# A change to a kernel

A Trainium2 kernel in raw Bass. Each change is traced through the code before it is run; then its result is given, and at the end why.

## The inputs

The reference program's inputs, by name, type and shape:

~~~text
L0_attn_x: float32 [16, 256, 128]
L0_attn_A_log: float32 [128, 16]
L0_attn_D_param: float32 [128]
L0_attn_W_bc: float32 [128, 32]
L0_attn_W_dt: float32 [128, 64]
L0_attn_W_dtproj: float32 [64, 128]
L0_attn_b_dtproj: float32 [128]
L0_ffn_gate_w: float32 [8, 128]
L0_ffn_w1: float32 [8, 128, 512]
L0_ffn_b1: float32 [8, 512]
L0_ffn_w2: float32 [8, 512, 128]
L0_ffn_b2: float32 [8, 128]
L1_attn_W_Q: float32 [128, 128]
L1_attn_W_K: float32 [128, 128]
L1_attn_W_V: float32 [128, 128]
L1_ffn_gamma: float32 [128]
L1_ffn_beta: float32 [128]
L1_ffn_Wg: float32 [8, 128]
L1_ffn_bg: float32 [8]
L1_ffn_W1: float32 [8, 512, 128]
L1_ffn_b1: float32 [8, 512]
L1_ffn_W2: float32 [8, 128, 512]
L1_ffn_b2: float32 [8, 128]
~~~

## The kernel

This version passes the check below. Parts that the changes do not touch are left out, as marked.

~~~python
from contextlib import ExitStack
import concourse.bass as bass
from concourse import mybir
ALU = mybir.AluOpType
ACT = mybir.ActivationFunctionType
AX_X = mybir.AxisListType.X
F32, F16, BF16 = mybir.dt.float32, mybir.dt.float16, mybir.dt.bfloat16
I32, U32 = mybir.dt.int32, mybir.dt.uint32
P = 128
SEQ, SLEN, D = 16, 256, 128
NTOK = SEQ * SLEN
TILES = NTOK // P
GROUPS = 8
TG = TILES // GROUPS
GC = TG * P
NS = 16
RANK = 64
NE = 8
HID = 512
HC = HID // P
HEADS, HD = 16, 8
LN_EPS = 1e-5
TOP_EPS = (1e-9, 1e-8)
BLOCKS = 72
TICKS = ((0, 7, 10, 11, 11, 11, 11, 11), (9,) * GROUPS)
LATE = 6
WINDOW = 4
CR = 4
PR = 4
SUMLAG = 3
FETCHED = 3
LEADS = (5, 9, 13)
BPG = 9
QKV = 2
VALUES = 6
EXPS = 7
DRAIN = 7
BACK = 4
FR = 3
DOWN = 4
XIN = 4
XR = 8
RR = 4
AHEAD = 4
PAIRS = 2 * TILES
CHUNK = 8
CHUNKS = PAIRS // CHUNK
POOL_HIGH = (1, 4, 6)
assert BLOCKS >= 2 * TILES + NE - 1 and all(sum(t) == BLOCKS for t in TICKS) and BLOCKS % XR == 0 and XR % 2 == 0 and BLOCKS % RR == 0
CLOSE = sum(TICKS[0][:-1]) + NS
class Steps:
    def __init__(self, eng, sem):
        self.eng, self.sem, self.n = eng, sem, 0
    def done(self, ins):
        ins.then_inc(self.sem, 1)
        self.n += 1
    def wait(self):
        self.eng.wait_ge(self.sem, self.n)
    def seq(self, ins):
        self.done(ins)
        self.wait()
def build(nc, a, out):
    ctx = ExitStack()
    with ctx:
        def sb(name, shape, dt=F32):
            return ctx.enter_context(nc.sbuf_tensor(name, shape, dt))
        def ps(name, shape, dt=F32):
            return ctx.enter_context(nc.psum_tensor(name, shape, dt))
        def sem(name):
            return ctx.enter_context(nc.semaphore(name))
        def dram(name, shape, dt):
            return nc.dram_tensor(name, shape, dt, kind="Internal").ap()
        rows_dram = [dram(f"rows{l}", [NTOK, 2 * D], F16) for l in range(2)]
        NRES = 2 * NTOK
# ... lines 75 to 92 left out
        xrT = sb("xrT", [P, 2, 4 * D], F16)
        arena = sb("arena", [P, 9 * HID // 2])
        res = sb("res", [P, RR, D])
# ... lines 96 to 113 left out
        cols = sb("cols", [P, 2 + NS])
        avec = sb("avec", [P, NS])
# ... lines 116 to 131 left out
        pb = ps("pb", [P, 4, GC])
# ... lines 133 to 136 left out
        s_small, s_first = sem("s_small"), sem("s_first")
# ... lines 138 to 146 left out
        s_row = [sem(f"s_row{i}") for i in range(XR)]
        s_sent = [sem(f"s_sent{i}") for i in range(RR)]
# ... lines 149 to 154 left out
        s_aexp = sem("s_aexp")
        s_avec = sem("s_avec")
# ... lines 157 to 172 left out
        s_bb = sem("s_bb")
        s_cT = sem("s_cT")
# ... lines 175 to 185 left out
        s_l1, s_gelu = sem("s_l1"), sem("s_gelu")
        s_l2, s_res = sem("s_l2"), sem("s_res")
# ... lines 188 to 198 left out
        starts = decay[:, :, :].rearrange("p n (s t) -> p n s t", t=SLEN)[:, :, :, 0:1]
        count_i, row_i = arena[:, 0:P].bitcast(I32), arena[:, P:P + 1].bitcast(I32)
        at_f = mask[:, :].bitcast(F32).rearrange("p (k q) -> p k q", k=2)
        var2, rstd2, tmp2 = (stats[:, :, :].rearrange("p t c -> p (t c)")[:, i * TILES:(i + 1) * TILES] for i in range(3))
        empty = stats[:, :, :].rearrange("p t c -> p (t c)")[:, 0:BLOCKS]
        hid_f = arena[:, 0:FR * HID].rearrange("p (r c) -> p r c", r=FR)
        hid = arena[:, 0:2 * HID].rearrange("p (r c) -> p r c", r=2)
        low_one = arena[:, 0:CHUNK * P].bitcast(BF16).rearrange("p (r i c) -> p r i c", r=2, c=P)
        high_one, high_row = (arena[:, 2 * HID + k * CHUNK * BLOCKS:2 * HID + (k + 1) * CHUNK * BLOCKS].bitcast(BF16)
                              .rearrange("p (r i c) -> p r i c", r=2, c=BLOCKS) for k in range(2))
        tmp_a, tmp_b = (arena[:, 2 * HID + k * GC:2 * HID + (k + 1) * GC] for k in range(2))
        yT = work[:, 7, :]
        q_of = (work[:, 0, :], work[:, 7, :])
        work_all = work[:, :, :].rearrange("p a c -> p (a c)")
        xn = work_all.rearrange("p (t c) -> p t c", c=D)
        x_all = x[:, :, :].rearrange("p t c -> p (t c)")
        xf = big[:, :].rearrange("p (t c) -> p t c", t=TILES)
        logits_all = logits[:, :, :].rearrange("p t k -> p (t k)")
        product = decay_all.rearrange("p (k t c) -> p k t c", k=2, t=TG)
        py = pb[:, 3, :]
        c_stage = xrow[:, :, :].rearrange("p r c -> p (r c)").bitcast(F32).rearrange("p (k c) -> p k c", k=2)
        SMALL = 12
        FIRST = 10
        PART = TILES // XIN
        def group(g):
            return bass.ds(g * GC, GC)
        def tile(g, t):
            return bass.ds(g * GC + t * P, P)
        def col(i):
            return bass.ds(i, 1)
        def ticks_of(l, g):
            return range(sum(TICKS[l][:g]), sum(TICKS[l][:g + 1]))
        def inverted_at(c):
            return 3 + 2 * c
        def po_of(l, b):
            return pb[:, 3, 0:D] if l == 1 and b % 2 else po[:, 0:D]
        def turned(par):
            return ph[:, 0, :] if par else py
        def logs(g):
            return tmp_b if g % 2 else tmp_a
        def results(l, i):
            return big[:, i * GC:(i + 1) * GC] if l else decay[:, i, :]
        def highs(e, c):
            for i in range(CHUNK):
                q = c * CHUNK + i
                ins = e.tensor_scalar(high_one[:, c % 2, i, :], count_h[:, 0:BLOCKS], at_f[:, 1, q:q + 1],
                                      float(P * (q + 1)), ALU.is_equal, ALU.mult)
            return ins
        def block_at(tick, lag):
            b = tick - lag
            return b if 0 <= b < BLOCKS else None
        def c_row(at):
            return c_ring[:, at % CR - 2, :] if at % CR >= 2 else work[:, at % CR, :]
        def leads(at):
            return at >= NS and at % NS in LEADS
        def follows(at):
            return leads(at - 2)
        def alone(at):
            return not leads(at) and not follows(at)
        def summed(at):
            return not follows(at)
        def upto(kind, at):
            return sum(kind(i) for i in range(at + 1))
        def product_row(at):
            return work[:, 2 + at % PR, :]
        def tick_at(g, n):
            if g == GROUPS - 1:
                return CLOSE - NS + n
            first = LATE if g == 1 else 0
            here = ticks_of(0, g)
            for i, tick in enumerate(here):
                if n == first + (2 * i + 1) * (NS - first) // (2 * len(here)):
                    return tick
            return None
        def experts_of(e):
            values = {}
            def of(b):
                if b not in values:
                    values[b] = e.value_load(eid[0:1, col(b)], min_val=0, max_val=NE - 1)
                return values[b]
            return of
        @block.sync
        def _(e):
# ... lines 282 to 295 left out
            def experts(i):
                l, n = i // NE, i % NE
                if i >= 8:
                    e.wait_ge(s_wlo, i - 7)
                e.dma_start(stage[:, i % 8, 0:HID], a[f"w1_{l}"][n]).then_inc(s_stage[i % 8], 16)
            for i in range(8):
                experts(i)
            def second(l):
                for n in range(0, NE, 2):
                    at = (l * NE + n) * HID
                    e.dma_start(w2f[:, at:at + 2 * HID].rearrange("p (n h) -> p n h", n=2),
                                a[f"w2_{l}"][n:n + 2].rearrange("n p h -> p n h")).then_inc(s_w2, 16)
# ... lines 308 to 311 left out
            for l in range(2):
                for g in range(GROUPS):
# ... lines 314 to 316 left out
                    if l == 0:
                        e.wait_ge(s_cT, g + 1)
                        e.dma_start(c_dram[:, group(g)], c_stage[112:128, g % 2, :]).then_inc(s_cst[g % 2], 16)
                        experts(8 + g)
                for k in range(2):
                    e.wait_ge(s_rout[k], 16 * (GROUPS // 2) * (l + 1))
                if l == 0:
# ... lines 324 to 327 left out
                    for g in range(GROUPS):
                        for n in range(NS):
                            at = g * NS + n
                            if at >= CR and leads(at - CR):
                                e.wait_ge(s_lead, upto(leads, at - CR))
                            elif at >= CR and follows(at - CR):
                                e.wait_ge(s_second, upto(follows, at - CR))
                            elif at >= CR:
                                e.wait_ge(s_prod, upto(alone, at - CR))
                            e.dma_start(c_row(at), c_dram[n:n + 1, group(g)].to_broadcast([P, GC]))\
                                .then_inc(s_c[at % CR], 16)
                for r in range(RR):
                    e.wait_ge(s_sent[r], 16 * (l + 1) * (BLOCKS // RR))
                if l == 0:
                    e.wait_ge(s_att, GROUPS + 1)
                for turn_ in range(0, GROUPS // BACK):
                    for q in range(BACK):
                        g = turn_ * BACK + q
                        e.wait_ge(s_x1, g + (1 + l * GROUPS))
                        for k in range(2):
                            e.dma_start(results(l, 2 * q + k).rearrange("p (t c) -> p t c", t=TG),
                                        res_dram[l][bass.ds(g * GC + k * NTOK, GC), :].rearrange(
                                            "(t p) c -> p t c", p=P)).then_inc(s_back[q], 16)
        @block.gpsimd
        def _(e):
# ... lines 353 to 381 left out
            def rows_low(l, g):
                e.wait_ge(s_rhi, l * GROUPS + g + 1)
                hi, lo = (rows[:, g % 2, :, k * D:(k + 1) * D] for k in range(2))
                e.tensor_tensor(lo, (xf if l else xn)[:, g * TG:(g + 1) * TG, :], hi, ALU.subtract).then_inc(s_rlo, 1)
            for i in range(2 * NE):
                if i % 2 == 0:
                    rows_low(0, i // 2)
                e.wait_ge(s_whi, i + 1)
                sl = slice(i * HID, (i + 1) * HID)
                e.tensor_tensor(w1l[:, sl], stage[:, i % 8, 0:HID], w1h[:, sl], ALU.subtract).then_inc(s_wlo, 1)
            e.wait_ge(s_wlo, 2 * NE)
            e.memset(starts, 0.0).then_inc(s_zero, 1)
            for l in range(2):
# ... lines 395 to 402 left out
                def indices_in(l):
                    for k in range(2):
                        e.wait_ge(s_rout[k], 16 * (GROUPS // 2) * (l + 1))
                    e.wait_ge(s_idx, l + 1)
                def fetch(b):
                    at = l * BLOCKS + b
                    if at >= XR:
                        e.wait_ge(s_xr, (at - XR) // 2 + 1)
                    e.indirect_dma_start(xrow[:, b % XR, :], None, rows_dram[l],
                                         bass.IndirectOffsetOnAxis(row_of[:, b:b + 1], 0)).then_inc(s_row[b % XR], 16)
                def send(b):
                    e.wait_ge(s_res, l * BLOCKS + b + 1)
                    e.indirect_dma_start(res_dram[l], bass.IndirectOffsetOnAxis(pair_of[:, b:b + 1], 0),
                                         res[:, b % RR, :], None, bounds_check=NRES - 1,
                                         oob_is_err=False).then_inc(s_sent[b % RR], 16)
                def blocks_tick(tick):
                    if tick + AHEAD < BLOCKS:
                        fetch(tick + AHEAD)
                    if (b := block_at(tick, DOWN + 2)) is not None:
                        send(b)
                def weigh(at):
                    e.wait_ge(s_c[at % CR], 16 * (at // CR + 1))
                    e.wait_ge(s_scan, at + 1 + NS)
                    e.tensor_tensor(product_row(at), product_row(at), c_row(at), ALU.mult).then_inc(s_prod, 1)
                for at in range(NS, GROUPS * NS) if l == 0 else ():
                    if at == NS + FETCHED:
                        indices_in(0)
# ... lines 430 to 442 left out
        def _(e):
# ... lines 444 to 449 left out
            for dst, src in first:
                e.dma_start(dst, src).then_inc(s_first, 16)
            def rstd_of(n, tiles):
                e.wait_ge(s_var, n)
                e.activation(rstd[:, tiles], vare[:, tiles], ACT.Sqrt).then_inc(s_rstd, 1)
            def weight(l, g):
                q = g % BACK
                e.wait_ge(s_topw, l + 1)
                e.wait_ge(s_back[q], g // BACK * 32 + (32 + l * (32 * GROUPS // BACK)))
                for t in range(TG):
                    at = results(l, 2 * q + 1)[:, t * D:(t + 1) * D]
                    ins = e.activation(at, at, ACT.Identity, scale=topw[:, 1, col(g * TG + t)])
                ins.then_inc(s_scl, 1)
            def gate_exp(n):
                e.wait_ge(s_expin, n)
                e.activation(logits_all, logits_all, ACT.Exp).then_inc(s_expout, 1)
            rstd_of(1, slice(0, PART))
            e.wait_ge(s_wt, 1)
# ... lines 468 to 470 left out
            def channels_out(g):
                e.wait_ge(s_xnT, g + 1)
                e.copy(xT[:, group(g)], py).then_inc(s_xT, 1)
            def c_out(g):
                e.wait_ge(s_parts, g + 1)
                e.wait_ge(s_bc, g + 1)
                if g >= 2:
                    e.wait_ge(s_cst[g % 2], 16 * (g // 2))
                e.copy(c_stage[96:128, g % 2, :], pb[96:128, 1 + g % 2, :]).then_inc(s_cT, 1)
            def softplus(g):
                e.wait_ge(s_pre, g + 1)
                if g >= 2:
                    e.wait_ge(s_delta, g)
                e.activation(logs(g), ph[:, g % 2, :], ACT.Abs, bias=cols[:, 0:1]).then_inc(s_abs, 1)
                if g % 2:
                    e.wait_ge(s_abs, g + 1)
                    for k in (g - 1, g):
                        st.done(e.activation(logs(k), logs(k), ACT.Exp, scale=-1.0))
                    st.wait()
                    for k in (g - 1, g):
                        e.activation(logs(k), logs(k), ACT.Ln, bias=1.0).then_inc(s_soft, 1)
            def weights_high(i):
                e.wait_ge(s_stage[i % 8], 32 if i >= NE else 16)
                sl = slice(i * HID, (i + 1) * HID)
                e.copy(w1h[:, sl], stage[:, i % 8, 0:HID]).then_inc(s_whi, 1)
            def rows_high(l, g):
                if l == 0:
                    e.wait_ge(s_xn, g + 1)
                else:
                    e.wait_ge(s_gb, g + 1)
                if g >= 2:
                    e.wait_ge(s_rout[g % 2], 16 * (g // 2 + l * GROUPS // 2))
                e.copy(rows[:, g % 2, :, 0:D], (xf if l else xn)[:, g * TG:(g + 1) * TG, :]).then_inc(s_rhi, 1)
            channels_out(0)
            rstd_of(2, slice(PART, TILES))
# ... lines 506 to 510 left out
                weights_high(2 * g)
                if g + 1 < GROUPS:
                    channels_out(g + 1)
                softplus(g)
                c_out(g)
                weights_high(2 * g + 1)
            e.activation(avec[:, :], cols[:, 2:2 + NS], ACT.Exp).then_inc(s_aexp, 1)
            gate_exp(1)
            def table_for(function):
                st.seq(e.activation(table[:, :], avec[0:1, 0:1], function))
            def decay_of(g, n):
                e.wait_ge(s_scan, g * NS + (n + 1))
                inner = [v.rearrange("p (s t) -> p s t", t=SLEN)[:, :, 1:SLEN] for v in (decay[:, n, :], big[:, group(g)])]
                e.activation(inner[0], inner[1], ACT.Exp, scale=avec[:, n:n + 1]).then_inc(s_a, 1)
            def block_in(l, b):
                pair = (l * BLOCKS + b) // 2
                e.wait_ge(s_xr, pair + 1)
                if pair >= 2:
                    e.wait_ge(s_l1, 2 * pair - 2)
                e.copy(xrT[:, pair % 2, :], px[:, 0:4 * D]).then_inc(s_xrout, 1)
            def block_gelu(l, b):
                at = l * BLOCKS + b
                e.wait_ge(s_l1, at + 1)
                if at >= FR:
                    e.wait_ge(s_l2, at - FR + 1)
                e.activation(hid_f[:, b % FR, :], ph[:, b % 2, :], ACT.Gelu).then_inc(s_gelu, 1)
            def block_out(l, b):
                at = l * BLOCKS + b
                e.wait_ge(s_l2, at + 1)
                e.wait_ge(s_sent[b % RR], 16 * (at // RR))
                e.copy(res[:, b % RR, :], po_of(l, b)).then_inc(s_res, 1)
            def blocks_tick(l, tick):
                if l == 1 and (b := block_at(tick, DOWN + 1)) is not None:
                    block_out(l, b)
                if (b := block_at(tick, 0)) is not None and b % 2 == 0:
                    block_in(l, b)
                if (b := block_at(tick, 2)) is not None:
                    block_gelu(l, b)
            def lows(c):
                e.wait_ge(s_slot, 1)
                if c >= 2:
                    e.wait_ge(s_inv, c - 1)
                for i in range(CHUNK):
                    q = c * CHUNK + i
                    ins = e.activation(low_one[:, c % 2, i, :], count_h[:, :], ACT.Abs, scale=-1.0,
                                       bias=at_f[:, 0, q:q + 1])
                st.seq(ins)
                one = low_one[:, c % 2, :, :].rearrange("p i c -> p (i c)")
                e.activation(one, one, ACT.Relu, scale=-1.0, bias=1.0).then_inc(s_lows, 1)
# ... lines 560 to 577 left out
            e.wait_ge(s_wlo, 2 * NE)
            e.wait_ge(s_avec, 1)
            lows(0)
            for n in range(NS):
# ... lines 582 to 593 left out
            def normalise(g):
                for t in range(TG):
                    ins = e.activation(work_all[:, tile(g, t)], x_all[:, tile(g, t)], ACT.Identity,
                                       bias=ntmp[:, col(g * TG + t)], scale=rstd[:, col(g * TG + t)])
                ins.then_inc(s_xn, 1)
# ... lines 599 to 612 left out
            def add_normalised(g):
                for t in range(TG):
                    ins = e.activation(x_all[:, tile(g, t)], x_all[:, tile(g, t)], ACT.Identity,
                                       bias=ntmp[:, col(g * TG + t)], scale=more[:, col(g * TG + t)])
                ins.then_inc(s_add, 1)
# ... lines 618 to 621 left out
            def head_exps(g):
                for k, at in enumerate((q_of[g % 2], work[:, 1, :])):
                    e.wait_ge(s_qks, g * 2 + (k + 2))
                    e.activation(at, at, ACT.Exp).then_inc(s_qke, 1)
            def head_group(g):
                for i, tick in enumerate(ticks_of(1, g)):
                    blocks_tick(1, tick)
                    if g + 1 < GROUPS:
                        if i == EXPS:
                            head_exps(g + 1)
# ... lines 632 to 646 left out
        def _(e):
            e.sem_inc(s_qkv, 1)
            e.wait_ge(s_const, 1)
            e.wait_ge(s_first, 16 * FIRST)
            def to_channels(src, g, dst=py):
                for t in range(TG):
                    ins = e.transpose(dst[:, t * P:(t + 1) * P], src[:, tile(g, t)], idf[:, :])
                ins.then_inc(s_xnT, 1)
            def gate_logits(l, g, src):
                for t in range(TG):
                    at = (g * TG + t) * NE
                    ins = e.matmul(po[:, at:at + NE], src[:, tile(g, t)], gate1[:, :] if l else gate[:, 0, :],
                                   start=True, stop=True)
                ins.then_inc(s_lg, 1)
            def ranks(l):
                e.wait_ge(s_mask, l + 1)
                e.matmul(py[:, 0:TILES * NE], upper[:, :], mask[:, :], start=True, stop=True)
                e.matmul(py[:, TILES * NE:2 * TILES * NE], ones[:, :], mask[:, :], start=True, stop=True)\
                    .then_inc(s_rank, 1)
# ... lines 666 to 671 left out
            for g in range(GROUPS):
# ... lines 673 to 678 left out
                if g >= 2:
                    e.wait_ge(s_relu, g - 1)
                    e.wait_ge(s_parts, g - 1)
                    e.wait_ge(s_cT, g - 1)
                e.matmul(ph[:, g % 2, :], wdelta[:, :], xT[:, group(g)], start=True, stop=True).then_inc(s_pre, 1)
                e.matmul(pb[:, 1 + g % 2, :], wbc[:, :], xT[:, group(g)], start=True, stop=True).then_inc(s_bc, 1)
# ... lines 685 to 690 left out
            def spread(g, n, bank, ready, c):
                e.matmul(pb[:, bank, :], pick[:, c + n:c + n + 1].to_broadcast([P, P]), parts[:, group(g)],
                         start=True, stop=True).then_inc(ready, 1)
            def b_row(g, n):
                at = g * NS + n
                if at >= 3 and leads(at - 3):
                    e.wait_ge(s_lead, upto(leads, at - 3))
                elif at >= 3 and follows(at - 3):
                    e.wait_ge(s_pair, upto(follows, at - 3))
                elif at >= 3:
                    e.wait_ge(s_scan, NS + at - 2)
                spread(g, n, at % 3, s_bb, 0)
            def y_sum(g, n):
                at = g * NS + n
                if follows(at):
                    return
                if leads(at):
                    e.wait_ge(s_pair, upto(follows, at + 2))
                else:
                    e.wait_ge(s_prod, upto(alone, at))
                if n == 0:
                    e.wait_ge(s_att, g + 1)
                e.matmul(py, idf[:, :], product_row(g * NS + n), start=(n == 0),
                         stop=(n == NS - (2 if follows(g * NS + NS - 1) else 1))).then_inc(s_ysum, 1)
            def block_turn(l, b):
                at = l * BLOCKS + b
                for k in range(2):
                    e.wait_ge(s_row[(b + k) % XR], 16 * ((at + k) // XR + 1))
                if at >= 2:
                    e.wait_ge(s_xrout, at // 2)
                for k in range(4):
                    ins = e.transpose(px[:, k * D:(k + 1) * D], xrow[:, (b + k // 2) % XR, k % 2 * D:(k % 2 + 1) * D],
                                      idh[:, :])
                ins.then_inc(s_xr, 1)
            def block_up(l, b, expert):
                at = l * BLOCKS + b
                en = expert(b)
                e.wait_ge(s_xrout, at // 2 + 1)
                if at >= 2:
                    e.wait_ge(s_gelu, at - 1)
                xh, xl = (xrT[:, b // 2 % 2, (b % 2 * 2 + k) * D:(b % 2 * 2 + k + 1) * D] for k in range(2))
                e.matmul(ph[:, b % 2, :].rearrange("p (c t) -> p c t", c=HC), b1_parts[:, :],
                         chosen[:, bass.ds(en * HC + l * NE * HC, HC)].unsqueeze(2).to_broadcast([P, HC, P]),
                         start=True, stop=False)
                for c in range(HC):
                    w = bass.ds(en * HID + (l * NE * HID + c * P), P)
                    o = ph[:, b % 2, c * P:(c + 1) * P]
                    e.matmul(o, w1h[:, w], xh, start=False, stop=False)
                    e.matmul(o, w1h[:, w], xl, start=False, stop=False)
                    ins = e.matmul(o, w1l[:, w], xh, start=False, stop=(c == HC - 1))
                ins.then_inc(s_l1, 1)
            def block_down(l, b, expert):
                at = l * BLOCKS + b
                en = expert(b)
                e.wait_ge(s_gelu, at + 1)
                if at >= 1:
                    e.wait_ge(s_res, at - l)
                o = po_of(l, b)
                e.matmul(o, chosen[:, bass.ds(en + l * NE, 1)].to_broadcast([P, P]), b2_parts[:, :],
                         start=True, stop=False)
                for c in range(HC):
                    ins = e.matmul(o, hid_f[:, b % FR, c * P:(c + 1) * P],
                                   w2f[:, bass.ds(en * HID + (l * NE * HID + c * D), D)], start=False, stop=(c == HC - 1))
                ins.then_inc(s_l2, 1)
            def blocks_tick(l, tick, expert):
                if (b := block_at(tick, 0)) is not None and b % 2 == 0:
                    block_turn(l, b)
                if (b := block_at(tick, 2)) is not None:
                    block_up(l, b, expert)
                if (b := block_at(tick, DOWN)) is not None:
                    block_down(l, b, expert)
            def invert(l, c):
                e.wait_ge(s_low1, l * CHUNKS + c + 1)
                for i in range(CHUNK):
                    e.matmul(po[:, 0:BLOCKS], low_one[:, c % 2, i, :], high_one[:, c % 2, i, :],
                             start=(c == 0 and i == 0), stop=False)
                    ins = e.matmul(po[:, 0:BLOCKS], low_one[:, c % 2, i, :], high_row[:, c % 2, i, :],
                                   start=False, stop=(c == CHUNKS - 1 and i == CHUNK - 1))
                ins.then_inc(s_inv, 1)
            def to_tokens(g):
                e.wait_ge(s_yT, g + 1)
                for t in range(TG):
                    ins = e.transpose(py[:, t * P:(t + 1) * P], yT[:, t * P:(t + 1) * P], idf[:, :])
                ins.then_inc(s_yTT, 1)
            def scan_group(g, expert):
                for n in range(NS):
# ... lines 777 to 793 left out
                    if n > SUMLAG:
                        y_sum(g, n - SUMLAG)
                    if (tick := tick_at(g, n)) is not None:
                        blocks_tick(0, tick, expert)
                if g == GROUPS - 1:
                    for n in range(NS - SUMLAG, NS):
                        y_sum(g, n)
                    for tick in range(CLOSE, BLOCKS + DRAIN):
                        blocks_tick(0, tick, expert)
                    to_tokens(g)
            expert = experts_of(e)
            b_row(0, 0)
            b_row(0, 1)
            for g in range(GROUPS):
                scan_group(g, expert)
            for g in range(GROUPS):
                e.wait_ge(s_xn, g + (GROUPS + 1))
                if g >= 2:
# ... lines 812 to 819 left out
            def head_products(g):
                if g > 0:
                    e.wait_ge(s_qks, 2 * g + 1)
                if g > 1:
                    e.wait_ge(s_att, g + GROUPS)
                for t in range(TG):
                    for k, w in enumerate((wqkv[:, 0:D], wkv[:, 0:D])):
                        ins = e.matmul(pb[:, k, t * D:(t + 1) * D], xT[:, tile(g, t)], w, start=True, stop=True)
                ins.then_inc(s_qkv, 1)
            def head_values(g):
                if g > 0:
                    e.wait_ge(s_tran, g + 1)
                for t in range(TG):
                    ins = e.matmul(pb[:, 2, t * D:(t + 1) * D], xT[:, tile(g, t)], wkv[:, D:2 * D],
                                   start=True, stop=True)
                ins.then_inc(s_v, 1)
            def head_group(g, expert):
                for i, tick in enumerate(ticks_of(1, g)):
                    blocks_tick(1, tick, expert)
                    if i == QKV and g + 1 < GROUPS:
                        head_products(g + 1)
                    if i == VALUES and g + 1 < GROUPS:
                        head_values(g + 1)
# ... lines 843 to 855 left out
        def _(e):
# ... lines 857 to 861 left out
            def stats_of(src, g):
                for t in range(TG):
                    ins = e.bn_stats(stats[:, bass.ds(g * TG + t, 1), :].rearrange("p a c -> p (a c)"),
                                     src[:, tile(g, t)])
                return ins
# ... lines 867 to 882 left out
            def normalise(dst, src, g):
                for t in range(TG):
                    ins = e.tensor_scalar(dst[:, tile(g, t)], src[:, tile(g, t)],
                                          mean[:, col(g * TG + t)],
                                          rstd[:, col(g * TG + t)], ALU.subtract, ALU.mult)
                return ins
            def lows(l, c):
                if c >= 2:
                    e.wait_ge(s_inv, l * CHUNKS + c - 1)
                if l == 0:
                    e.wait_ge(s_lows, c + 1)
                for i in range(CHUNK if l else 0):
                    q = c * CHUNK + i
                    e.tensor_scalar(low_one[:, c % 2, i, :], count_h[:, :], at_f[:, 0, q:q + 1], None,
                                    ALU.is_equal)
                if l == 0 or c in POOL_HIGH:
                    e.wait_ge(s_high1, POOL_HIGH.index(c) + CHUNKS + 1 if l else c + 1)
                else:
                    st.seq(highs(e, c))
                e.tensor_scalar(high_row[:, c % 2, :, :].rearrange("p i c -> p (i c)"),
                                high_one[:, c % 2, :, :].rearrange("p i c -> p (i c)"), 0.0, row_f[:, 0:1],
                                ALU.is_gt, ALU.mult).then_inc(s_low1, 1)
            def rows_at(l):
                e.wait_ge(s_inv, (l + 1) * CHUNKS)
                v = po[:, 0:BLOCKS]
                st.seq(e.tensor_scalar(empty, v, 0.0, float(NRES + P), ALU.is_equal, ALU.mult))
                st.seq(e.scalar_tensor_tensor(out=pair_of[:, :], in0=v, scalar=float(-P), in1=empty,
                                              op0=ALU.add, op1=ALU.add))
                e.tensor_scalar(row_of[:, :], pair_of[:, :], NTOK - 1, None, ALU.bitwise_and).then_inc(s_idx, 1)
            def route(l):
                full, scratch = [P, TILES, NE], [0]
                def place(n):
                    scratch[0] += n
                    return work_all[:, scratch[0] - n:scratch[0]]
                def tk(v):
                    return v.rearrange("p (t k) -> p t k", t=TILES)
# ... lines 919 to 934 left out
                number = count[:, 0:NE].unsqueeze(1).to_broadcast(full)
                e.tensor_tensor(first, number, two[:, :, 0:1].to_broadcast(full), ALU.is_equal)
                st.seq(e.tensor_tensor(second, number, two[:, :, 1:2].to_broadcast(full), ALU.is_equal))
                e.tensor_tensor(tk(mask[:, :]), first, second, ALU.add).then_inc(s_mask, 1)
                e.tensor_tensor(logits[:, :, :], logits[:, :, :], top[:, :, 0:1].to_broadcast(full),
                                ALU.subtract).then_inc(s_expin, 1)
                e.wait_ge(s_rank, l + 1)
                rank, tot = tk(py[:, 0:TILES * NE]), tk(py[:, TILES * NE:2 * TILES * NE])
                st.seq(e.tensor_copy(totals, tot))
                for n in range(NE):
                    ins = e.tensor_tensor_scan(upto[:, :, n], ones[:, 0:TILES], totals[:, :, n], 0.0, ALU.mult, ALU.add)
                st.seq(ins)
                st.seq(e.tensor_scalar(base, upto[:, TILES - 1, :], 1.0 / P, None, ALU.mult))
                over3 = over.rearrange("p (k j) -> p k j", k=NE)
                st.seq(e.tensor_tensor(over3, base.unsqueeze(2).to_broadcast([P, NE, TILES]),
# ... lines 950 to 967 left out
                st.seq(e.tensor_reduce(hit[0:1, :], hits3, AX_X, ALU.add))
                e.tensor_scalar(eid[:, :], hit[0:1, :], float(NE - 1), None, ALU.min).then_inc(s_slot, 1)
                for c in range(CHUNKS if l else 0):
                    lows(l, c)
# ... lines 972 to 994 left out
            def arrived(i):
                e.wait_ge(s_x[i], 16)
                for g in range(i * GROUPS // XIN, (i + 1) * GROUPS // XIN):
                    st.done(stats_of(x_all, g))
# ... lines 999 to 1001 left out
            def scan_input(g):
                e.wait_ge(s_bc, g + 1)
                src, left = pb[:, 1 + g % 2, :], hid[:, 0, :]
                st.seq(e.tensor_copy(parts[:, group(g)], src))
                e.tensor_tensor(left[64:128, :], src[64:128, :], parts[64:128, group(g)], ALU.subtract).then_inc(s_parts, 1)
                e.wait_ge(s_parts, g + 1)
                st.seq(e.tensor_copy(parts[64:128, group(g)], left[64:128, :]))
                st.seq(e.tensor_tensor(parts[96:128, group(g)], left[96:128, :], parts[96:128, group(g)], ALU.subtract))
            def above_zero(g):
                e.wait_ge(s_abs, g + 1)
                e.tensor_scalar(big[:, group(g)], ph[:, g % 2, :], cols[:, 0:1], 0.0, ALU.add, ALU.max).then_inc(s_relu, 1)
            def soft(g, log):
                e.wait_ge(s_soft, g + 1)
                e.wait_ge(s_relu, g + 1)
                e.tensor_tensor(big[:, group(g)], big[:, group(g)], log, ALU.add).then_inc(s_delta, 1)
                st.seq(e.engine_nop())
            AHEAD = 2
# ... lines 1019 to 1030 left out
            for pair in range(0, GROUPS // 2 - 1):
# ... lines 1032 to 1035 left out
                normalise(work_all, x_all, g + 3).then_inc(s_xn, 1)
                scan_input(g + 2)
                for k in range(2):
                    soft(g + k, logs(k))
                above_zero(g + 2)
                if pair == 0:
                    e.wait_ge(s_b1h, 1)
                    e.tensor_tensor(b1_parts[64:128, :], pb[64:128, 0, 0:P], b1_parts[64:128, :], ALU.subtract)
                    e.tensor_tensor(bgate[:, :], bgate[:, :], pb[:, 0, P:P + NE], ALU.add)
                    e.tensor_scalar(gate1[:, :], gate[:, 1, :], gbc[:, 0:1], None, ALU.mult).then_inc(s_b1p, 1)
            scan_input(GROUPS - 1)
            above_zero(GROUPS - 1)
            for g in (GROUPS - 2, GROUPS - 1):
                soft(g, logs(g))
            e.wait_ge(s_aexp, 1)
            e.tensor_scalar(avec[:, :], avec[:, :], -1.0, None, ALU.mult).then_inc(s_avec, 1)
            e.wait_ge(s_rlo, GROUPS)
            e.wait_ge(s_lg, GROUPS)
            st.seq(e.tensor_copy(logits_all, po[:, 0:TILES * NE]))
            route(0)
            def block_out(l, b):
                at = l * BLOCKS + b
                e.wait_ge(s_l2, at + 1)
                if at >= RR:
                    e.wait_ge(s_sent[b % RR], 16 * (at // RR))
                e.tensor_copy(res[:, b % RR, :], po[:, 0:D]).then_inc(s_res, 1)
            def blocks_tick(l, tick):
                if (b := block_at(tick, DOWN + 1)) is not None:
                    block_out(l, b)
            dx = work[:, 6, :]
            def drive(g, n):
                at = g * NS + n
                e.wait_ge(s_bb, at + 1)
                e.tensor_tensor(pb[:, at % 3, :], dx, pb[:, at % 3, :], ALU.mult).then_inc(s_bx, 1)
            def scan(g, n):
                at = g * NS + n
                e.wait_ge(s_a, at + 1)
                e.wait_ge(s_bx, at + 1)
                if alone(at) and at >= PR:
                    e.wait_ge(s_ysum, upto(summed, at - PR))
                e.tensor_tensor_scan(product_row(at) if alone(at) else pb[:, at % 3, :], decay[:, n, :], pb[:, at % 3, :],
                                     0.0, ALU.mult, ALU.add).then_inc(s_scan, 1)
            def weigh(g, n):
                at = g * NS + n
                e.wait_ge(s_c[at % CR], 16 * (at // CR + 1))
                e.wait_ge(s_scan, g * NS + (n + 1 + NS))
                if leads(at):
                    e.wait_ge(s_ysum, upto(summed, at - PR))
                    e.tensor_tensor(product_row(at), pb[:, at % 3, :], c_row(at), ALU.mult).then_inc(s_lead, 1)
                elif follows(at):
                    e.tensor_tensor(pb[:, at % 3, :], pb[:, at % 3, :], c_row(at), ALU.mult).then_inc(s_second, 1)
                else:
                    e.tensor_tensor(product_row(at), product_row(at), c_row(at), ALU.mult).then_inc(s_prod, 1)
            def join(at):
                e.wait_ge(s_lead, upto(leads, at))
                e.wait_ge(s_second, upto(follows, at))
                e.tensor_tensor(product_row(at - 2), product_row(at - 2), pb[:, at % 3, :], ALU.add).then_inc(s_pair, 1)
            def begin_scan(g):
                st.seq(e.tensor_tensor(dx, big[:, group(g)], xT[:, group(g)], ALU.mult))
                drive(g, 0)
            def skip_in(g):
                e.wait_ge(s_ysum, upto(summed, g * NS + NS - 1))
                e.scalar_tensor_tensor(out=yT, in0=xT[:, group(g)], scalar=cols[:, 1:2], in1=py,
                                       op0=ALU.mult, op1=ALU.add).then_inc(s_yT, 1)
            def end_scan(g):
                e.wait_ge(s_yTT, g + 1)
                e.tensor_tensor(x_all[:, group(g)], x_all[:, group(g)], py, ALU.add).then_inc(s_att, 1)
            def scan_group(g):
                for n in range(NS):
                    if n + 1 < NS:
                        drive(g, n + 1)
                    if (tick := tick_at(g, n)) is not None:
                        blocks_tick(0, tick)
                    scan(g, n)
                    if not alone(g * NS + n):
                        weigh(g, n)
                    if follows(g * NS + n):
                        join(g * NS + n)
                    for c in range(CHUNKS):
                        if inverted_at(c) == g * NS + n + 1:
                            lows(0, c)
                    if inverted_at(CHUNKS) == g * NS + n + 1:
                        rows_at(0)
                    if n >= 1 and g == 0:
                        weigh(g, n - 1)
                    if n == SUMLAG - 1 and g > 0:
                        skip_in(g - 1)
                    if n == SUMLAG and g > 0:
# ... lines 1124 to 1147 left out
            st.seq(e.scalar_tensor_tensor(out=tmp2, in0=vare[:, :], scalar=-LN_EPS, in1=tmp2,
                                          op0=ALU.add, op1=ALU.mult))
            e.tensor_scalar(var2, tmp2, LN_EPS, None, ALU.add).then_inc(s_var, 1)
            e.wait_ge(s_rstd, 4)
            st.seq(e.reciprocal(rstd2, rstd2))
# ... lines 1153 to 1157 left out
            def scaled(g):
                e.wait_ge(s_xn, g + (GROUPS + 1))
                for t in range(TG):
                    at, i = tile(g, t), g * TG + t
                    ins = e.scalar_tensor_tensor(out=big[:, at], in0=work_all[:, at], scalar=rstd2[:, i:i + 1],
                                                 in1=gb[:, 0, :], op0=ALU.mult, op1=ALU.mult)
                ins.then_inc(s_xf, 1)
            def shifted(g):
                e.wait_ge(s_xf, g + 1)
                v = big[:, group(g)].rearrange("p (t c) -> p t c", t=TG)
                e.tensor_tensor(v, v, gb[:, 1, :].unsqueeze(1).to_broadcast([P, TG, D]), ALU.add).then_inc(s_gb, 1)
# ... lines 1169 to 1184 left out
            def head_shift(g):
                psq = pb[:, 0, :].rearrange("p (c d) -> p c d", d=HD)
                psk = pb[:, 1, :].rearrange("p (t d h) -> p t d h", t=TG, d=HD)
                e.wait_ge(s_qkv, g + 2)
                e.tensor_reduce(qmax, psq, AX_X, ALU.max)
                st.seq(e.tensor_reduce(kmax.rearrange("p (t d) -> p t d", t=TG), psk, AX_X, ALU.max))
                e.tensor_tensor(q_of[g % 2].rearrange("p (c d) -> p c d", d=HD), psq,
                                qmax.unsqueeze(2).to_broadcast([P, TG * HEADS, HD]), ALU.subtract).then_inc(s_qks, 1)
                e.tensor_tensor(k_.rearrange("p (t d h) -> p t d h", t=TG, d=HD), psk,
                                kmax.rearrange("p (t d) -> p t d", t=TG).unsqueeze(3).to_broadcast(
                                    [P, TG, HD, HEADS]), ALU.subtract).then_inc(s_qks, 1)
# ... lines 1196 to 1209 left out
            def head_turn(g):
                e.wait_ge(s_qks, 1 + 2 * min(g + 2, GROUPS))
                st.seq(e.tensor_tensor(turn.rearrange("p (t c d) -> p t d c", t=TG, d=HD),
                                       raw.rearrange("p (t d c) -> p t d c", t=TG, d=HD),
                                       ksum.rearrange("p (t d) -> p t d", t=TG).unsqueeze(3).to_broadcast(
                                           [P, TG, HD, HD]), ALU.mult))
            def head_out(g):
                st.seq(e.tensor_tensor(product[:, 1, :, :].rearrange("p t c -> p (t c)"),
                                       q_of[g % 2].rearrange("p (x d) -> p x d", d=HD).unsqueeze(2).to_broadcast(
                                           [P, TG * HEADS, HD, HD]),
                                       turn.rearrange("p (t c) -> p t c", c=HD * HD).unsqueeze(2).to_broadcast(
                                           [P, TG, HEADS, HD * HD]), ALU.mult))
                st.seq(e.tensor_reduce(o_, product[:, 1, :, :].rearrange("p t (x d) -> p (t x) d", d=HD), AX_X, ALU.add))
                o3 = o_.rearrange("p (c d) -> p c d", d=HD)
                st.seq(e.tensor_tensor(o3, o3, qsum.unsqueeze(2).to_broadcast([P, TG * HEADS, HD]), ALU.mult))
                e.tensor_tensor(x_all[:, group(g)], x_all[:, group(g)], o_, ALU.add).then_inc(s_att, 1)
# ... lines 1226 to 1236 left out
def kernel(**inputs):
# ... lines 1238 to 1242 left out
    def columns(b):
        return b.reshape(NE, HC, P).transpose(2, 0, 1).reshape(P, NE * HC)
# ... lines 1245 to 1259 left out
    aps = {k: nc.dram_tensor("in_" + k, w.shape, mybir.dt.from_np(w.dtype), kind="ExternalInput").ap()
           for k, w in arrays.items()}
    out = nc.dram_tensor("out", [NTOK, D], F32, kind="ExternalOutput").ap()
# ... lines 1263 to 1266 left out
~~~

## The check

Each version is built for the chip and then run in the instruction-level simulator with its race detector on. The run must end, and the outputs must be finite and agree with the reference within bounds. A version can fail by a data race, a semaphore race, a deadlock, NaN or inf, wrong values, a read of memory that it has not written, or a refusal by the build. The simulator fills memory that was never written with NaN and refuses most reads of bytes that still belong to an earlier tile.

## Change 1, to the kernel above

~~~diff
--- before.py
+++ after.py
@@ -22,6 +22,7 @@
 LN_EPS = 1e-5
 TOP_EPS = (1e-9, 1e-8)
 BLOCKS = 72
+WORKED = 71
 TICKS = ((0, 7, 10, 11, 11, 11, 11, 11), (9,) * GROUPS)
 LATE = 6
 WINDOW = 4
@@ -46,7 +47,7 @@
 CHUNK = 8
 CHUNKS = PAIRS // CHUNK
 POOL_HIGH = (1, 4, 6)
-assert BLOCKS >= 2 * TILES + NE - 1 and all(sum(t) == BLOCKS for t in TICKS) and BLOCKS % XR == 0 and XR % 2 == 0 and BLOCKS % RR == 0
+assert BLOCKS > WORKED >= 2 * TILES + NE - 1 and all(sum(t) == BLOCKS for t in TICKS) and BLOCKS % XR == 0 and XR % 2 == 0 and BLOCKS % RR == 0
 CLOSE = sum(TICKS[0][:-1]) + NS
 class Steps:
     def __init__(self, eng, sem):
@@ -206,7 +207,7 @@
         low_one = arena[:, 0:CHUNK * P].bitcast(BF16).rearrange("p (r i c) -> p r i c", r=2, c=P)
         high_one, high_row = (arena[:, 2 * HID + k * CHUNK * BLOCKS:2 * HID + (k + 1) * CHUNK * BLOCKS].bitcast(BF16)
                               .rearrange("p (r i c) -> p r i c", r=2, c=BLOCKS) for k in range(2))
-        tmp_a, tmp_b = (arena[:, 2 * HID + k * GC:2 * HID + (k + 1) * GC] for k in range(2))
+        tmp_a, tmp_b = res[:, :, :].rearrange("p r c -> p (r c)"), xrT[:, :, :].rearrange("p k c -> p (k c)").bitcast(F32)
         yT = work[:, 7, :]
         q_of = (work[:, 0, :], work[:, 7, :])
         work_all = work[:, :, :].rearrange("p a c -> p (a c)")
@@ -246,7 +247,9 @@
             return ins
         def block_at(tick, lag):
             b = tick - lag
-            return b if 0 <= b < BLOCKS else None
+            return b if 0 <= b < WORKED else None
+        def of_slot(l, b, slots):
+            return l * len(range(b % slots, WORKED, slots)) + b // slots
         def c_row(at):
             return c_ring[:, at % CR - 2, :] if at % CR >= 2 else work[:, at % CR, :]
         def leads(at):
@@ -337,7 +340,7 @@
                             e.dma_start(c_row(at), c_dram[n:n + 1, group(g)].to_broadcast([P, GC]))\
                                 .then_inc(s_c[at % CR], 16)
                 for r in range(RR):
-                    e.wait_ge(s_sent[r], 16 * (l + 1) * (BLOCKS // RR))
+                    e.wait_ge(s_sent[r], 16 * (l + 1) * len(range(r, WORKED, RR)))
                 if l == 0:
                     e.wait_ge(s_att, GROUPS + 1)
                 for turn_ in range(0, GROUPS // BACK):
@@ -411,12 +414,12 @@
                     e.indirect_dma_start(xrow[:, b % XR, :], None, rows_dram[l],
                                          bass.IndirectOffsetOnAxis(row_of[:, b:b + 1], 0)).then_inc(s_row[b % XR], 16)
                 def send(b):
-                    e.wait_ge(s_res, l * BLOCKS + b + 1)
+                    e.wait_ge(s_res, l * WORKED + b + 1)
                     e.indirect_dma_start(res_dram[l], bass.IndirectOffsetOnAxis(pair_of[:, b:b + 1], 0),
                                          res[:, b % RR, :], None, bounds_check=NRES - 1,
                                          oob_is_err=False).then_inc(s_sent[b % RR], 16)
                 def blocks_tick(tick):
-                    if tick + AHEAD < BLOCKS:
+                    if tick + AHEAD < WORKED:
                         fetch(tick + AHEAD)
                     if (b := block_at(tick, DOWN + 2)) is not None:
                         send(b)
@@ -486,6 +489,9 @@
                     e.wait_ge(s_abs, g + 1)
                     for k in (g - 1, g):
                         st.done(e.activation(logs(k), logs(k), ACT.Exp, scale=-1.0))
+                    if g == 1:
+                        e.wait_ge(s_first, 16 * FIRST)
+                        e.activation(avec[:, :], cols[:, 2:2 + NS], ACT.Exp).then_inc(s_aexp, 1)
                     st.wait()
                     for k in (g - 1, g):
                         e.activation(logs(k), logs(k), ACT.Ln, bias=1.0).then_inc(s_soft, 1)
@@ -514,7 +520,6 @@
                 softplus(g)
                 c_out(g)
                 weights_high(2 * g + 1)
-            e.activation(avec[:, :], cols[:, 2:2 + NS], ACT.Exp).then_inc(s_aexp, 1)
             gate_exp(1)
             def table_for(function):
                 st.seq(e.activation(table[:, :], avec[0:1, 0:1], function))
@@ -526,18 +531,18 @@
                 pair = (l * BLOCKS + b) // 2
                 e.wait_ge(s_xr, pair + 1)
                 if pair >= 2:
-                    e.wait_ge(s_l1, 2 * pair - 2)
+                    e.wait_ge(s_l1, l * WORKED + max(b - 2, 0))
                 e.copy(xrT[:, pair % 2, :], px[:, 0:4 * D]).then_inc(s_xrout, 1)
             def block_gelu(l, b):
-                at = l * BLOCKS + b
+                at = l * WORKED + b
                 e.wait_ge(s_l1, at + 1)
                 if at >= FR:
                     e.wait_ge(s_l2, at - FR + 1)
                 e.activation(hid_f[:, b % FR, :], ph[:, b % 2, :], ACT.Gelu).then_inc(s_gelu, 1)
             def block_out(l, b):
-                at = l * BLOCKS + b
+                at = l * WORKED + b
                 e.wait_ge(s_l2, at + 1)
-                e.wait_ge(s_sent[b % RR], 16 * (at // RR))
+                e.wait_ge(s_sent[b % RR], 16 * of_slot(l, b, RR))
                 e.copy(res[:, b % RR, :], po_of(l, b)).then_inc(s_res, 1)
             def blocks_tick(l, tick):
                 if l == 1 and (b := block_at(tick, DOWN + 1)) is not None:
@@ -714,11 +719,12 @@
                          stop=(n == NS - (2 if follows(g * NS + NS - 1) else 1))).then_inc(s_ysum, 1)
             def block_turn(l, b):
                 at = l * BLOCKS + b
-                for k in range(2):
-                    e.wait_ge(s_row[(b + k) % XR], 16 * ((at + k) // XR + 1))
+                here = range(b, min(b + 2, WORKED))
+                for k in here:
+                    e.wait_ge(s_row[k % XR], 16 * (of_slot(l, k, XR) + 1))
                 if at >= 2:
                     e.wait_ge(s_xrout, at // 2)
-                for k in range(4):
+                for k in range(2 * len(here)):
                     ins = e.transpose(px[:, k * D:(k + 1) * D], xrow[:, (b + k // 2) % XR, k % 2 * D:(k % 2 + 1) * D],
                                       idh[:, :])
                 ins.then_inc(s_xr, 1)
@@ -727,7 +733,7 @@
                 en = expert(b)
                 e.wait_ge(s_xrout, at // 2 + 1)
                 if at >= 2:
-                    e.wait_ge(s_gelu, at - 1)
+                    e.wait_ge(s_gelu, l * WORKED + b - 1)
                 xh, xl = (xrT[:, b // 2 % 2, (b % 2 * 2 + k) * D:(b % 2 * 2 + k + 1) * D] for k in range(2))
                 e.matmul(ph[:, b % 2, :].rearrange("p (c t) -> p c t", c=HC), b1_parts[:, :],
                          chosen[:, bass.ds(en * HC + l * NE * HC, HC)].unsqueeze(2).to_broadcast([P, HC, P]),
@@ -740,7 +746,7 @@
                     ins = e.matmul(o, w1l[:, w], xh, start=False, stop=(c == HC - 1))
                 ins.then_inc(s_l1, 1)
             def block_down(l, b, expert):
-                at = l * BLOCKS + b
+                at = l * WORKED + b
                 en = expert(b)
                 e.wait_ge(s_gelu, at + 1)
                 if at >= 1:
@@ -909,7 +915,7 @@
                 st.seq(e.scalar_tensor_tensor(out=pair_of[:, :], in0=v, scalar=float(-P), in1=empty,
                                               op0=ALU.add, op1=ALU.add))
                 e.tensor_scalar(row_of[:, :], pair_of[:, :], NTOK - 1, None, ALU.bitwise_and).then_inc(s_idx, 1)
-            def route(l):
+            def route(l, meanwhile=()):
                 full, scratch = [P, TILES, NE], [0]
                 def place(n):
                     scratch[0] += n
@@ -938,6 +944,8 @@
                 e.tensor_tensor(tk(mask[:, :]), first, second, ALU.add).then_inc(s_mask, 1)
                 e.tensor_tensor(logits[:, :, :], logits[:, :, :], top[:, :, 0:1].to_broadcast(full),
                                 ALU.subtract).then_inc(s_expin, 1)
+                for g in meanwhile:
+                    soft(g, logs(g))
                 e.wait_ge(s_rank, l + 1)
                 rank, tot = tk(py[:, 0:TILES * NE]), tk(py[:, TILES * NE:2 * TILES * NE])
                 st.seq(e.tensor_copy(totals, tot))
@@ -1039,25 +1047,23 @@
                     soft(g + k, logs(k))
                 above_zero(g + 2)
                 if pair == 0:
+                    e.wait_ge(s_aexp, 1)
+                    e.tensor_scalar(avec[:, :], avec[:, :], -1.0, None, ALU.mult).then_inc(s_avec, 1)
                     e.wait_ge(s_b1h, 1)
                     e.tensor_tensor(b1_parts[64:128, :], pb[64:128, 0, 0:P], b1_parts[64:128, :], ALU.subtract)
                     e.tensor_tensor(bgate[:, :], bgate[:, :], pb[:, 0, P:P + NE], ALU.add)
                     e.tensor_scalar(gate1[:, :], gate[:, 1, :], gbc[:, 0:1], None, ALU.mult).then_inc(s_b1p, 1)
             scan_input(GROUPS - 1)
             above_zero(GROUPS - 1)
-            for g in (GROUPS - 2, GROUPS - 1):
-                soft(g, logs(g))
-            e.wait_ge(s_aexp, 1)
-            e.tensor_scalar(avec[:, :], avec[:, :], -1.0, None, ALU.mult).then_inc(s_avec, 1)
             e.wait_ge(s_rlo, GROUPS)
             e.wait_ge(s_lg, GROUPS)
             st.seq(e.tensor_copy(logits_all, po[:, 0:TILES * NE]))
-            route(0)
+            route(0, (GROUPS - 2, GROUPS - 1))
             def block_out(l, b):
-                at = l * BLOCKS + b
+                at = l * WORKED + b
                 e.wait_ge(s_l2, at + 1)
                 if at >= RR:
-                    e.wait_ge(s_sent[b % RR], 16 * (at // RR))
+                    e.wait_ge(s_sent[b % RR], 16 * of_slot(l, b, RR))
                 e.tensor_copy(res[:, b % RR, :], po[:, 0:D]).then_inc(s_res, 1)
             def blocks_tick(l, tick):
                 if (b := block_at(tick, DOWN + 1)) is not None:
@@ -1104,13 +1110,13 @@
                 for n in range(NS):
                     if n + 1 < NS:
                         drive(g, n + 1)
-                    if (tick := tick_at(g, n)) is not None:
-                        blocks_tick(0, tick)
                     scan(g, n)
                     if not alone(g * NS + n):
                         weigh(g, n)
                     if follows(g * NS + n):
                         join(g * NS + n)
+                    if (tick := tick_at(g, n)) is not None:
+                        blocks_tick(0, tick)
                     for c in range(CHUNKS):
                         if inverted_at(c) == g * NS + n + 1:
                             lows(0, c)
~~~

### Trace

1. The diff in order.
- `WORKED = 71` and the assert.
- `tmp_a`, `tmp_b` move from `arena` to `res` and `xrT`.
- `block_at` is bounded by WORKED; `of_slot` is new.
- Sync's final `s_sent` wait, `send`'s `s_res` wait and the `fetch` bound change.
- The `avec` Exp moves into `softplus(1)` behind an `s_first` wait.
- `block_in`, `block_gelu`, `block_out`, `block_turn`, `block_up`, `block_down` get new counts.
- `route` takes `meanwhile`; soft(6) and soft(7) run inside route(0).
- The `avec` negation moves to pair 0 on VectorE.
- VectorE's layer 0 `blocks_tick` moves after scan, weigh and join.

2. Is 71 enough? 8192 routed pairs over 8 experts in blocks of 128 need at most 64 + 7 = 71. `2 * TILES + NE - 1` is 71, so block 71 is always empty and dropping it loses no pair. `BLOCKS` stays 72, so the index tables keep their shapes.

3. `s_row`, XR = 8. Slots 0..6 are fetched 9 times a layer; slot 7 takes 7..63, which is 8 times. `of_slot(1, 7, 8)` = 8 + 0, so the wait is 16·9, the ninth fetch of slot 7. For slot 6 in layer 1, b = 6: 9 + 0 + 1 = 10. Both match. `fetch` keeps `at = l * BLOCKS + b`: for l = 1, b = 0 it waits `s_xr` ≥ 33, and pair 32 (blocks 64, 65) is slot 0's last reader. For b = 6 it waits (78-8)//2+1 = 36, pair 35, which read block 70.

4. `block_turn` at b = 70: `here` is one block, so two transposes write `px[:, 0:2*D]` and `s_xr` rises once. Pairs stay 36 a layer, so `at // 2` with 72 remains right. `block_in` still copies `px[:, 0:4 * D]`. Is the upper half unwritten? Pair 34 wrote it and `s_xrout` ordered that; its copy goes to an xrT half that block 71 would have read, and nobody does.

5. `block_in` reuse of `xrT[:, pair % 2]`: l = 0, b = 4 waits `s_l1` ≥ 2, blocks 0 and 1. Layer 0, b = 70 waits 68, covering 66 and 67. Layer 1, b = 0 waits 71, all of layer 0. Layer 1, b = 2 waits 71 + 0; that half's last user is block 70, count 71. Layer 1, b = 4 waits 73, its blocks 0 and 1.

6. `block_up`, layer 1, b = 0: of layer 0's gelus the last to read `ph[:, 0]` is that of block 70, count 71, but the wait is only 71 - 1 = 70. Does anything else hold it? Layer 0's `block_down(70)` on the same queue waited `s_gelu` ≥ 71 before any layer 1 block. Hence the short count is harmless. For b = 1 the wait is 71, and block 69 suffices.

7. `hid_f` has FR = 3 and 71 is not a multiple of 3. Layer 1, b = 0 writes row 0, last read by block 69, which needs `s_l2` ≥ 70; the wait gives 69. b = 1 needs 71 and gets 70. A possible WAR. However, `block_gelu` first waits `s_l1` ≥ 72 or 73, set by layer 1 matmuls issued after every layer 0 `block_down` on TensorE. The Trainium skill's TensorE page states that matmuls start and complete in program order, so those reads are finished. The suspicion ends there.

8. `block_down`: l = 0 waits `s_res` ≥ b, the evacuation of block b - 1 from `po`. Layer 1, b = 0: 71 - 1 = 70, while block 70's evacuation is count 71. The chain closes it: Sync waits all `s_sent` before `s_back`; each send followed its `s_res`; `weight` waits `s_back`, and PE waits `e.wait_ge(s_xn, g + (GROUPS + 1))` downstream of that data (combine partly left out). Layer 1, b = 2 waits 72, covering b = 0 in `po`.

9. `s_sent`, RR = 4: slots 0..2 send 18 times a layer, slot 3 17 times (3..67). Sync's `len(range(r, WORKED, RR))` gives those. Scalar's layer 1 b = 3 waits 16·17, b = 7 waits 16·18. `send(70)` runs at tick 76, inside `BLOCKS + DRAIN` = 79.

10. `tmp_a` in `res`: 4·128 fp32 = 512 = GC. `tmp_b` in `xrT`: 1024 fp16, bitcast to 512 fp32. Softplus writes both before soft reads them. The first later writers are `block_out(0, 0)` on VectorE and `block_in(0, 0)` on ScalarE. VectorE runs soft(7) with `st.seq(e.engine_nop())` before its own `block_out`. ScalarE's `block_in` waits `s_xr`, which needs fetched rows, which need `indices_in` and `s_idx`, incremented by `rows_at(0)` after route(0). Both are ordered. Unshown uses of `res` or `xrT` during setup cannot be seen.

11. soft(6), soft(7) after the `s_expin` increment. Could ScalarE stall beforehand? `softplus(7)` waits `s_delta` ≥ 7 while soft(6) needs it; the same pattern at g = 3 in the passing code implies an unseen initial increment of one, so it needs soft(5), which pair 2 already ran. `s_soft` 7 and 8 precede `gate_exp(1)`; `s_relu` 8 comes from `above_zero(7)`. `soft` is defined before the call, and `big` groups 6, 7 are disjoint from route's `work_all` scratch.

12. `avec`: Exp waits `s_first` ≥ 160, the count TensorE also uses; whether `cols` columns 2.. come under it is in the left-out `first` list. `s_aexp` rises before the two Ln steps; VectorE takes it after soft(0), soft(1), so no cycle. `decay_of` follows `s_avec`; `table_for` follows `gate_exp`'s `s_expin`, later on VectorE than the negation. No remaining ACT read overlaps.

13. The moved `blocks_tick`. PE's `block_down(T-4)` needs `block_out(T-5)`, now after scan(g, n). Does scan(g, n) need anything PE issues later? When `alone`, it needs `s_ysum` through at - 4; for n > SUMLAG + 1 the printed `y_sum(g, n - SUMLAG)` puts that in PE step n - 1. Pool's `send(T-6)` needs the `block_out` of an earlier tick. At group 7, n = 5: block_out follows weigh(5), needing y_sum(1), issued at PE n = 4. At g = 2, n = 0: y_sum(12) of group 1 came at n = 15. Every edge traced here from VectorE's scan and weigh points to an earlier step; scan_group's left-out part holds the group-edge sums.

14. Weighing. The riskiest access is layer 1's first `hid_f` and `ph` writes under counts no longer aligned with 3 or 2; in-order matmul completion behind `s_l1` and `block_down`'s `s_gelu` wait close them. The new aliases are ordered by `s_idx`. The residue is in left-out lines: a stale BLOCKS count or the `cols` load. The forecast is a pass.

Verdict before the run: it passes the check (chance of passing: 82 in 100).

### Result

The version failed with a data race.

~~~text
PsumBankConflict: PSUM bank conflict (core 0): PE WRITE(pb) and the earlier Activation READ(pb) both use PSUM bank 2, partitions 96-127, and nothing orders them: the earlier instruction is Activation instruction #79 and engine PE is only synchronized with Activation instructions through #78.
Prior Instruction I-2189 : ACT TensorCopy wait:S[s_cst1]>=48 out=[dt.float32@xrow_set+98816:[[1024, 32], [1, 512]]] in=[dt.float32@pb_set+197632:[[2048, 32], [1, 512]]]  update:S[s_cT]++1
Current Instruction I-3838 :  PE Matmult out=[dt.float32@pb_set+1024:[[2048, 128], [1, 512]]] in=[dt.bfloat16@parts_set:[[4096, 128], [1, 512]], dt.bfloat16@pick_set+2:[[32, 128], [0, 128]]] start_tensor_calc=True stop_tensor_calc=True tile_size=(128, 128) tile_position=(0, 0)  update:S[s_bb]++1
~~~

## Trying a fix

I-3838 is PE's `b_row(0, 2)`: pb+1024 is `pb[:, 2, :]`, the pick offset is 2. I-2189 is ScalarE's `c_out(7)`, as `s_cst1` >= 48 is 16 * (7 // 2). `b_row` waits only from `at` 3 on. Before, the avec Exp followed `c_out(7)` on ScalarE, and VectorE waited `s_aexp` before `route(0)`, whose `s_mask` likely reaches PE through `ranks(0)`. Moving the Exp into `softplus(1)` removed that order. `soft(7)` now waits only for the Ln of `softplus(7)`, ahead of `c_out(7)`, which fits 78 against 79. A repair must order all C evacuations before the first B rows. `s_cT` counts exactly those, so PE waits for GROUPS of them; the early Exp stays. `c_out(6)`, bank 1, comes under the same count.

~~~diff
--- before.py
+++ after.py
@@ -809,4 +809,5 @@
                     to_tokens(g)
             expert = experts_of(e)
+            e.wait_ge(s_cT, GROUPS)
             b_row(0, 0)
             b_row(0, 1)
~~~

`c_out(7)` raises `s_cT` to 8, so every read of banks 1 and 2 by ScalarE precedes the B rows. It needs `s_parts`, `s_bc` and an earlier C store, none of which depends on a B row, so no cycle is seen. The remaining risk is a second fault hidden so far: another order that `s_aexp` gave in left-out lines, a stale block count, or the moved `blocks_tick`. A pass is more likely than not. Chance of passing: 77 in 100.

The patched version passed the check.

The run confirms that the one `s_cT` wait removes the conflict and uncovers no second fault; the patched version was not run on a chip. It cures the fault and keeps the early Exp, but "all C evacuations before the first B rows" is more than a repair must supply: `b_row(0, 0)` writes bank 0, so its overlap with `c_out(7)` is given up. "waits only for the Ln" is false: `soft` also waits `s_relu`. Nor are its waits new: the diff leaves them as they were and moves the call behind the `s_mask` increment, so `soft(7)` cannot reach PE through that increment. What orders PE through instruction 78 is in lines left out. The `ranks(0)` route was a guess, since its call is left out too.

## Why change 1 failed

The deciding rule is the Trainium skill's PSUM page: two engines on one bank and quadrant need semaphore order, since the hardware does not arbitrate. Before the change the only cover was a side effect: a wait for the `avec` Exp also covered all earlier ScalarE work. The lines that carried this order from VectorE on to PE are not all printed. The other printed wait, `s_cT` ≥ `g - 1`, reaches only 6. A chip could raise `PSUM_COLLISION` or copy wrong C values; whether the timing would meet is not run.

The trace in hindsight. Step 12 went wrong. It tested the moved Exp only at its new place ("`s_aexp` rises before the two Ln steps") and checked readers of `avec`. It never asked what else the old `s_aexp` wait ordered.

Step 13 repeated the gap. It noted that `b_row(0, 0)` and `b_row(0, 1)` precede the loop but did not ask who last read the banks that the first B rows write. The printed `1 + g % 2` and `at % 3` answer that.

Step 11 put `s_soft` 7 and 8 before `gate_exp(1)` without noticing that `c_out(7)` lies between them. It also closed the `s_delta` count by an inferred unseen increment, resting on the passing code. Step 14 then named layer 1's first `hid_f` and `ph` writes as the riskiest and left the residue to a stale `BLOCKS` count or the `cols` load; the fault was none of these, and the patched version passes with those lines unchanged.

To carry over. When a change moves an increment earlier on its engine, list every instruction it used to follow there and no longer follows. For each later access by another engine that conflicts with one of them, find which remaining wait still orders the two. In PSUM, any two accesses to one bank and quadrant by different engines conflict.
